# A change to a kernel

A Trainium2 kernel in raw Bass. Each change is traced through the code before it is run; then its result is given, and at the end why.

## The inputs

From the reference program:

~~~python
kernel_name = 'mk_dlrm_tower_d1_rec_r8_851d7a'
~~~

The reference program's inputs, by name, type and shape:

~~~text
dense_ctx: float32 [2048, 16]
ids: int32 [2048, 40]
tbl_0: float32 [1000, 64]
tbl_1: float32 [12500, 64]
tbl_2: float32 [1250, 64]
tbl_3: float32 [1250, 64]
tbl_4: float32 [125000, 64]
tbl_5: float32 [12500, 64]
tbl_6: float32 [12500, 64]
tbl_7: float32 [1000, 64]
tbl_8: float32 [125000, 64]
tbl_9: float32 [12500, 64]
tbl_10: float32 [1000, 64]
tbl_11: float32 [1000, 64]
tbl_12: float32 [1000, 64]
tbl_13: float32 [125000, 64]
tbl_14: float32 [1000, 64]
tbl_15: float32 [1250, 64]
tbl_16: float32 [1250, 64]
tbl_17: float32 [12500, 64]
tbl_18: float32 [1000, 64]
tbl_19: float32 [1250, 64]
tbl_20: float32 [1000, 64]
tbl_21: float32 [1000, 64]
tbl_22: float32 [1250, 64]
tbl_23: float32 [12500, 64]
tbl_24: float32 [1250, 64]
tbl_25: float32 [12500, 64]
tbl_26: float32 [12500, 64]
tbl_27: float32 [1000, 64]
tbl_28: float32 [1250, 64]
tbl_29: float32 [1000, 64]
tbl_30: float32 [1000, 64]
tbl_31: float32 [1000, 64]
tbl_32: float32 [1000, 64]
tbl_33: float32 [1000, 64]
tbl_34: float32 [1000, 64]
tbl_35: float32 [1000, 64]
tbl_36: float32 [1000, 64]
tbl_37: float32 [1000, 64]
tbl_38: float32 [1000, 64]
tbl_39: float32 [1000, 64]
W_top1: float32 [796, 512]
b_top1: float32 [512]
W_top2: float32 [512, 256]
b_top2: float32 [256]
W_top3: float32 [256, 1]
L0_rec_param: float32 [64, 780, 64]
~~~

## The kernel

This version passes the check below.

~~~python
from contextlib import ExitStack
from itertools import product
import concourse.bass as bass
import numpy as np
from concourse import mybir
F32 = mybir.dt.float32
I32 = mybir.dt.int32
ALU = mybir.AluOpType
ACT = mybir.ActivationFunctionType
AX = mybir.AxisListType
P = 128
FIELDS = 40
E = 64
B = 2048
CH = 512
NCH = B // CH
BT = CH // P
DENSE = 16
H1, H2 = 512, 256
DUOS = FIELDS // 2
FIELD_AT = list(range(34, 40)) + list(range(34))
HOT = [0, 1, 2]
WARMING = 5
ACT_ONES = [3, 5, 9, 11, 15]
VOCAB = 1000
PIECES = 8
PIECE = VOCAB // PIECES
MOST = PIECE // 16 * 16
ROWS = 8
ROW_DUOS = [[0, 1, 2, 3], [4, 5, 6, 7]]
KEPT = ROW_DUOS[0] + ROW_DUOS[1]
HALVES = len(ROW_DUOS)
SIDE = ROWS // 2
BATCH = 4
NB = FIELDS * FIELDS // 32
NU = BATCH * NB
class Chunk:
    def __init__(self, second, dve_sums, order, pool_sums=()):
        self.samples = [(m, 0) for m in range(SIDE, DUOS)] + [(m, 1) for m in range(second, DUOS)]
        self.samples.sort()
        self.field_units = []
        for m in range(DUOS):
            done = [d for x, h in self.samples if x == m for d in ROW_DUOS[h]]
            self.field_units += [("full", m, k) for k in range(m) if k not in done]
            if m % 2:
                self.field_units.append(("diag", m - 1, m))
        self.nf = len(self.field_units) // BATCH
        self.ns = len(self.samples)
        self.dve_sums = dve_sums
        self.pool_sums = list(pool_sums)
        self.act_sums = [i for i in range(self.ns) if i not in dve_sums and i not in pool_sums]
        self.batches = []
        for n, x in enumerate(order):
            self.batches.append(("fields" if x == "f" else "samples", order[:n].count(x)))
        self.at = {x: n for n, x in enumerate(self.batches)}
        assert self.batches[-1] == ("fields", self.nf - 1) and order.count("s") == self.ns and len(order) == NB
        self.first = {}
        self.last = {}
        for u in range(NU):
            kind, x = self.batches[u // BATCH]
            used = self.field_units[BATCH * x + u % BATCH][1:] if kind == "fields" else self.samples[x][:1]
            for d in used:
                self.last[d] = u
            for d in range(max(used) + 1):
                self.first.setdefault(d, u)
        self.fgroups = -(-self.nf // 8)
        self.sgroups = -(-self.ns // 8)
        self.groups = [(kind, g) for g in range(4) for kind in ("fields", "samples")]
        self.groups = [x for x in self.groups if x[1] < (self.fgroups if x[0] == "fields" else self.sgroups)]
        ends = [("samples", self.sgroups - 1), ("fields", self.fgroups - 1)]
        self.groups = [x for x in self.groups if x not in ends] + ends
        self.group_no = {x: n for n, x in enumerate(self.groups)}
KINDS = [
    Chunk(second=16, dve_sums=[1, 5, 8, 11, 15, 18], order="ffssfffsffsfsfsffsfsffsfsfsffsfsffsfsfsffsfsffsfsf"),
    Chunk(second=14, dve_sums=[2, 5, 7, 9, 11, 14, 16, 19], order="ffsfsffsfsfsfsfsffsfsfsfsfsfsffsfsfsfsfsffsfsfsfsf"),
    Chunk(second=10, dve_sums=[0, 3, 6, 8, 9, 13, 15], order="ffssfffsssfsfsfsfsfssfsfsfsfsfsffsssfsfsfsfssfsfsf", pool_sums=[17, 19, 22, 24]),
]
KIND_OF = [0, 1, 1, 2]
CHUNKS = [KINDS[x] for x in KIND_OF]
FIELDS_BEFORE = [sum(x.nf for x in CHUNKS[:c]) for c in range(NCH)]
QUADS = BATCH // 2
SLOTS = 16
GROUP_BATCHES = SLOTS // QUADS
PER_GROUP = P // (2 * ROWS)
NG = 7
DENSE_ROW = P - DENSE
for _kind in KINDS:
    assert len(_kind.groups) == NG and 2 * ROWS * _kind.ns <= P * _kind.sgroups - DENSE
ZGROUPS_BEFORE = [sum(x.fgroups for x in CHUNKS[:c]) for c in range(NCH + 1)]
SGROUPS_BEFORE = [sum(x.sgroups for x in CHUNKS[:c]) for c in range(NCH)]
ALL_SGROUPS = [(c, g) for c in range(NCH) for g in range(CHUNKS[c].sgroups)]
SUM_PLACES = 2
RING = 3
PROD = 6
DPROD = 5
APROD = 6
POOL_PROD = 4
POOL_LATE = 10
FOLDS = 5
SLACK = 1
LAYER_BATCHES = (9, 14, 19, 24, 29, 35, 41)
RAW = 4
STAGE = 4
ZS = 9
TURN = 10
LEAD = 12
FIRST_LEAD = 4
SUM_AT = {}
for _c in range(NCH):
    for _b, (_kind, _x) in enumerate(CHUNKS[_c].batches):
        if _kind == "fields" and (_c, _x) != (NCH - 1, CHUNKS[_c].nf - 1):
            _next = CHUNKS[_c].batches[(_b + 1) % NB][0]
            SUM_AT[NU * _c + BATCH * _b + (6 if _next == "samples" else 5)] = (_c, _x)
def apart(at):
    return not any(at - 4 <= x <= at for x in SUM_AT)
AUX_AT = {}
DUO_AT = {}
_at = -TURN
for _c in range(NCH):
    _first = CHUNKS[_c].first
    _early = min(_first[_d] - TURN * _d for _d in range(DUOS))
    for _d in range(DUOS):
        _at = max(_at + TURN - 1, NU * _c + TURN * _d + _early - (LEAD if _c else FIRST_LEAD))
        _at = max(0, min(_at, NU * _c + _first[_d]))
        DUO_AT[_c, _d] = _at
        if _at < NU * _c + _first[_d] - 4:
            DUO_AT[_c, _d] = next((_at + u for u in (0, 1, -1, 2, -2, 3) if apart(_at + u)), _at)
        AUX_AT.setdefault(DUO_AT[_c, _d], []).append(("duo", _c, _d))
def clear(at):
    return not any(at - 5 < x < at + 4 for x in AUX_AT)
def place(at, use):
    AUX_AT.setdefault(next((u for u in range(at, at + 12) if clear(u)), at), []).append(use)
BACK_AT = (3, 5, 6)
for _at, _d in zip(BACK_AT, HOT):
    AUX_AT.setdefault(_at, []).append(("back", 0, _d))
LAYERS = [("h1", 0), ("h1", 1), ("h1", 2), ("h1", 3), ("h2", 0), ("h2", 1), ("y", 0)]
for _c in range(NCH - 1):
    for _b, (_x, _n) in zip(LAYER_BATCHES, LAYERS):
        place(NU * (_c + 1) + BATCH * _b, (_x, _c, _n))
REDUCE_AT = {}
ROOM = {"h1": 5, "h2": 3}
_waiting = []
for _n in range(NCH * NU):
    _c, _u = divmod(_n, NU)
    _kind, _x = CHUNKS[_c].batches[_u // BATCH]
    if _kind == "samples" and _x in CHUNKS[_c].dve_sums:
        _waiting.append((_c, _x, _u % BATCH))
    _room = (_n in SUM_AT) + sum(ROOM.get(x[0], 0) for x in AUX_AT.get(_n + 1, ()))
    if _n == NCH * NU - 1 or len(_waiting) == DPROD:
        _room = max(_room, len(_waiting) if _n == NCH * NU - 1 else 1)
    for _ in range(min(_room, len(_waiting))):
        REDUCE_AT.setdefault(_n, []).append(_waiting.pop(0))
ACT_AT = {}
_at = 0
for _c in range(NCH):
    for _i in CHUNKS[_c].act_sums:
        for _t in range(BATCH):
            _at = max(_at + 3, 4 * (NB * _c + CHUNKS[_c].at["samples", _i] + 1) + 2 * _t + SLACK)
            ACT_AT.setdefault(_at // 4, []).append((_c, _i, _t))
_last = {}
for _n, _sums in ACT_AT.items():
    for _c, _i, _t in _sums:
        _last[_c, _i // PER_GROUP] = max(_last.get((_c, _i // PER_GROUP), 0), BATCH * _n + 6)
for _n, _sums in REDUCE_AT.items():
    for _c, _i, _t in _sums:
        _last[_c, _i // PER_GROUP] = max(_last.get((_c, _i // PER_GROUP), 0), _n + 4)
for _i in CHUNKS[-1].pool_sums:
    _x = NCH - 1, _i // PER_GROUP
    _last[_x] = max(_last.get(_x, 0), NU * (NCH - 1) + BATCH * CHUNKS[-1].at["samples", _i] + 3 + POOL_LATE)
for _c, _g in sorted(_last):
    if (_c, _g) != (NCH - 1, CHUNKS[-1].sgroups - 1):
        place(_last[_c, _g], ("turn", _c, _g))
AUX = [x for at in sorted(AUX_AT) for x in AUX_AT[at]]
AUX_NO = {x: n for n, x in enumerate(AUX)}
PLACE = {}
FREED = {}
_until = []
for _c in range(NCH):
    for _d in range(0, DUOS, 2):
        _free = [n for n, last in enumerate(_until) if last + RING + 1 < DUO_AT[_c, _d]]
        _n = _free[0] if _free else len(_until)
        FREED[_c, _d] = _until[_n] if _free else None
        _until[_n : _n + 1] = [NU * _c + max(CHUNKS[_c].last[_d], CHUNKS[_c].last[_d + 1])]
        PLACE[_c, _d], PLACE[_c, _d + 1] = 2 * _n, 2 * _n + 1
PLACES = 2 * len(_until)
GATHERS = [(_c, _d) for _c in range(NCH) for _d in range(DUOS) if _c or _d not in HOT]
STAGED = [x for x in GATHERS if x[1] not in KEPT]
def pair_index(r, c):
    return r * (2 * FIELDS - 1 - r) // 2 + c - r - 1
def fm_mlp_kernel(nc, dense_t, ids_t, hot_ids, tables, param_b, W1g, b1t, W2t, b2t, W3t, out):
    out_v = out.rearrange("(a n) o -> a (n o)", n=CH)
    with ExitStack() as ctx:
        def sb(name, shape, dt=F32):
            return ctx.enter_context(nc.sbuf_tensor(name, shape, dt))
        def sem(name):
            return ctx.enter_context(nc.semaphore(name))
        ident = sb("ident", [P, P])
        sel = sb("sel", [P, 62])
        idx = sb("idx", [P, NCH, FIELDS, BT], I32)
        kept = sb("kept", [P, 2, HALVES, BT, SIDE * P])
        stage = sb("stage", [P, STAGE, BT, P])
        emb = sb("emb", [P, PLACES, CH])
        raw = sb("raw", [P, RAW, BATCH * P])
        prod = sb("prod", [P, PROD, 2, CH])
        act_prod = sb("act_prod", [P, APROD, 2, CH])
        dve_prod = sb("dve_prod", [P, DPROD, 2, CH])
        sums = sb("sums", [P, BT, SUM_PLACES * P])
        z = sb("z", [P, ZS, CH])
        W1 = sb("W1", [P, NG, H1])
        W2 = sb("W2", [P, H1 // P, H2])
        W3 = sb("W3", [P, H2 // P])
        b1 = sb("b1", [P, H1 // P])
        b2 = sb("b2", [P, H2 // P])
        h1 = sb("h1", [P, H1 // P, CH])
        h2 = sb("h2", [P, H2 // P, CH])
        y_out = h1[0:1, 0, :]
        codes = sb("codes", [P, PIECES])
        less = sb("less", [P, PIECES])
        ring = ctx.enter_context(nc.psum_tensor("ring", [P, RING, 2, CH], F32))
        z_ps = ctx.enter_context(nc.psum_tensor("z_ps", [P, CH], F32))
        aux = ctx.enter_context(nc.psum_tensor("aux", [P, CH], F32))
        first_idx_loaded = sem("first_idx_loaded")
        idx_loaded = sem("idx_loaded")
        ids_loaded = sem("ids_loaded")
        ids_cast = sem("ids_cast")
        ids_zero = sem("ids_zero")
        rows_made = sem("rows_made")
        ids_spread = sem("ids_spread")
        hot_loaded = [sem(f"hot_loaded{i}") for i in range(len(HOT))]
        codes_made = sem("codes_made")
        codes_negated = sem("codes_negated")
        dve_ones = sem("dve_ones")
        act_ones = sem("act_ones")
        act_offs = sem("act_offs")
        act_ids_copied = sem("act_ids_copied")
        hot_used = sem("hot_used")
        consts_loaded = sem("consts_loaded")
        next_W1_loaded = sem("next_W1_loaded")
        consts_made = sem("consts_made")
        ident_zero = sem("ident_zero")
        sel_zero = sem("sel_zero")
        sums_zero = sem("sums_zero")
        pool_waited = sem("pool_waited")
        kept_gathered = [[sem(f"kept_gathered{i}_{j}") for j in range(len(KEPT))] for i in range(2)]
        stage_gathered = [sem(f"stage_gathered{i}") for i in range(STAGE)]
        raw_loaded = [sem(f"raw_loaded{i}") for i in range(RAW)]
        unit_ready = sem("unit_ready")
        prod_done = sem("prod_done")
        act_reduced = sem("act_reduced")
        dve_reduced = sem("dve_reduced")
        pool_folded = sem("pool_folded")
        pool_reduced = sem("pool_reduced")
        group_summed = sem("group_summed")
        z_saved = sem("z_saved")
        dense_loaded = sem("dense_loaded")
        aux_ready = sem("aux_ready")
        aux_saved = sem("aux_saved")
        tail_ready = sem("tail_ready")
        tail_saved = sem("tail_saved")
        stored = sem("stored")
        def staged(c, d):
            if d in KEPT:
                half, at = divmod(KEPT.index(d), SIDE)
                return kept[:, c % 2, half, :, P * at : P * at + P], kept_gathered[c % 2][KEPT.index(d)], (
                    c // 2 - (d in HOT and c % 2 == 0)
                )
            n = STAGED.index((c, d))
            return stage[:, n % STAGE, :, :], stage_gathered[n % STAGE], n // STAGE
        def hot_table(j, side):
            at = j * 2 * CH + side * PIECES * E
            return act_prod.rearrange("p a b n -> p (a b n)")[0:PIECE, at : at + PIECES * E]
        def hot_side(side):
            return slice(E * side, E * side + len(HOT))
        hot_ids_i = h1.bitcast(I32)[:, 2, :]
        hot_ids_f = h1[:, 3, :]
        hot_rows = h1[:, 0, :].rearrange("p (j n) -> p j n", n=P)
        def act_ids(j):
            return dve_prod[0:PIECE, j, 1, :]
        def act_tmp(n):
            return dve_prod[0:PIECE, n % 2, 0, :]
        def spread_id(j, side):
            return ring[:, j, side, :]
        def one_hot(side, k):
            return (kept[0:PIECE, 1, k // BT, k % BT, :], z[0:PIECE, k, :])[side]
        def z_place(c, kind, g):
            return (NG * c + CHUNKS[c].group_no[kind, g]) % ZS
        def z_tenant(c, kind, g):
            return (NG * c + CHUNKS[c].group_no[kind, g] - ZS) // NG
        def sampled(c, i, t):
            if i in CHUNKS[c].pool_sums:
                return BT * CHUNKS[c].pool_sums.index(i) + t
            if i in CHUNKS[c].dve_sums:
                return BT * (sum(len(x.dve_sums) for x in CHUNKS[:c]) + CHUNKS[c].dve_sums.index(i)) + t
            return BT * (sum(len(x.act_sums) for x in CHUNKS[:c]) + CHUNKS[c].act_sums.index(i)) + t
        def dve_group_end(c, g):
            mine = sum(1 for i in CHUNKS[c].dve_sums if i < PER_GROUP * (g + 1))
            return BT * (sum(len(x.dve_sums) for x in CHUNKS[:c]) + mine)
        def act_group_end(c, g):
            mine = sum(1 for i in CHUNKS[c].act_sums if i < PER_GROUP * (g + 1))
            return BT * (sum(len(x.act_sums) for x in CHUNKS[:c]) + mine)
        def pool_group_end(c, g):
            return BT * sum(1 for i in CHUNKS[c].pool_sums if i < PER_GROUP * (g + 1))
        def pool_prod(n):
            half, t = divmod(n % POOL_PROD, 2)
            return kept[:, NCH % 2, half, 2 * t : 2 * t + 2, :]
        def field_prod(c, j, t):
            return prod[:, (BATCH * (FIELDS_BEFORE[c] + j) + t) % PROD, :, :]
        def sums_place(c, g):
            return P * ((SGROUPS_BEFORE[c] + g) % SUM_PLACES)
        def sums_of(c, i):
            at = sums_place(c, i // PER_GROUP) + 2 * ROWS * (i % PER_GROUP)
            return slice(at, at + 2 * ROWS)
        def sums_tenant(c, i):
            n = SGROUPS_BEFORE[c] + i // PER_GROUP - SUM_PLACES
            return ALL_SGROUPS[n] if n >= 0 else None
        def h1_bank(m):
            return ring[:, (NCH * NU - RING + m // 2) % RING, m % 2, :]
        def h2_bank(m):
            return ring[:, (NCH * NU - 1) % RING, m, :]
        block = ctx.enter_context(nc.Block())
        @block.sync
        def _(sp):
            def load_weights(n):
                if n >= RAW:
                    sp.wait_ge(unit_ready, BATCH * (n - RAW + 1))
                sp.dma_start(raw[:, n % RAW, :], param_b[NB * KIND_OF[n // NB] + n % NB]).then_inc(raw_loaded[n % RAW], 16)
            def load_dense(c):
                tenant = z_tenant(c, "samples", CHUNKS[c].sgroups - 1)
                if tenant >= 0:
                    sp.wait_ge(aux_ready, AUX_NO["h1", tenant, H1 // P - 1] + 1)
                else:
                    sp.wait_ge(aux_ready, AUX_NO["duo", 0, HOT[-1]] + 1)
                sp.dma_start(
                    z[DENSE_ROW:, z_place(c, "samples", CHUNKS[c].sgroups - 1), :], dense_t[:, CH * c : CH * c + CH]
                ).then_inc(dense_loaded, 16)
            sp.dma_start(idx[:, 0, :, :], ids_t[:, 0, :, :]).then_inc(first_idx_loaded, 16)
            for side in range(2):
                sp.dma_start(hot_ids_i[hot_side(side)], hot_ids[side]).then_inc(ids_loaded, 16)
            for j, d in enumerate(HOT):
                for side in range(2):
                    whole = tables[2 * d + side].rearrange("(p k) e -> p (k e)", k=PIECES)
                    for at, to in ((0, MOST), (MOST, PIECE)):
                        sp.dma_start(hot_table(j, side)[at:to], whole[at:to]).then_inc(hot_loaded[j], 16)
            for n in range(RAW):
                load_weights(n)
            sp.dma_start(idx[:, 1:, :, :], ids_t[:, 1:, :, :]).then_inc(idx_loaded, 16)
            for n in range(RAW, 3 * RAW):
                load_weights(n)
            sp.dma_start(b1[:], b1t).then_inc(consts_loaded, 16)
            sp.dma_start(b2[:], b2t).then_inc(consts_loaded, 16)
            sp.dma_start(W3[:], W3t).then_inc(consts_loaded, 16)
            sp.dma_start(W1[:], W1g[0]).then_inc(consts_loaded, 16)
            sp.dma_start(W2[:], W2t).then_inc(consts_loaded, 16)
            for n in range(3 * RAW, NCH * NB):
                load_weights(n)
                if n % NB == LAYER_BATCHES[-1]:
                    load_dense(n // NB)
                c = n // NB - 1
                if n % NB == LAYER_BATCHES[-1] and c >= 0 and KIND_OF[c] != KIND_OF[c + 1]:
                    sp.wait_ge(aux_ready, AUX_NO["h1", c, H1 // P - 1] + 1)
                    sp.dma_start(W1[:], W1g[KIND_OF[c + 1]]).then_inc(next_W1_loaded, 16)
        @block.gpsimd
        def _(pool):
            pool.memset(ident[:], 0.0).then_inc(ident_zero, 1)
            pool.wait_ge(ident_zero, 1)
            pool.affine_select(
                out=ident[:], in_=ident[:], compare_op=ALU.not_equal, fill=1.0, base=0, pattern=[[-1, P]],
                channel_multiplier=1,
            ).then_inc(consts_made, 1)
            pool.iota(
                codes[:], pattern=[[1, PIECES]], base=0, channel_multiplier=PIECES, allow_small_or_imprecise_dtypes=True
            ).then_inc(codes_made, 1)
            pool.wait_ge(first_idx_loaded, 16)
            pool.sem_inc(pool_waited, 1)
            for n, (c, d) in enumerate(GATHERS):
                to, landed, times = staged(c, d)
                if n == DUOS - len(HOT):
                    pool.wait_ge(idx_loaded, 16)
                    pool.wait_ge(aux_ready, AUX_NO["duo", 0, HOT[-1]] + 1)
                if d in KEPT:
                    if c >= 2:
                        pool.wait_ge(prod_done, NU * (c - 2) + BATCH * (CHUNKS[c - 2].at["samples", CHUNKS[c - 2].ns - 1] + 1))
                elif STAGED.index((c, d)) >= STAGE:
                    tenant = STAGED[STAGED.index((c, d)) - STAGE]
                    pool.wait_ge(aux_ready, AUX_NO["duo", tenant[0], tenant[1]] + 1)
                for i, (f, t) in enumerate(product((2 * d, 2 * d + 1), range(BT))):
                    if n and i == (0 if c else 1):
                        _, landed_last, times_last = staged(*GATHERS[n - 1])
                        pool.wait_ge(landed_last, 16 * 2 * BT * (times_last + 1))
                        pool.sem_inc(pool_waited, 1)
                    pool.indirect_dma_start(
                        to[:, t, E * (f % 2) : E * (f % 2) + E], None, tables[f],
                        bass.IndirectOffsetOnAxis(ap=idx[:, c, f, t : t + 1], axis=0),
                    ).then_inc(landed, 16)
            for n, (i, t) in enumerate(product(CHUNKS[NCH - 1].pool_sums, range(BT))):
                c = NCH - 1
                pool.wait_ge(aux_ready, AUX_NO["turn", sums_tenant(c, i)[0], sums_tenant(c, i)[1]] + 1)
                pool.wait_ge(prod_done, NU * c + BATCH * CHUNKS[c].at["samples", i] + t + 1)
                part = pool_prod(n).rearrange("p a (j e) -> p (a j) e", e=E)
                half = E // 2
                for fold in range(FOLDS):
                    pool.tensor_tensor(
                        part[:, :, :half], part[:, :, :half], part[:, :, half : 2 * half], ALU.add
                    ).then_inc(pool_folded, 1)
                    pool.wait_ge(pool_folded, FOLDS * n + fold + 1)
                    half //= 2
                pool.tensor_tensor(sums[:, t, sums_of(c, i)], part[:, :, 0], part[:, :, 1], ALU.add).then_inc(
                    pool_reduced, 1
                )
        @block.scalar
        def _(act):
            def save_aux(kind, c, n):
                act.wait_ge(aux_ready, AUX_NO[kind, c, n] + 1)
                if kind == "duo":
                    if n % 2 == 0 and FREED[c, n] is not None:
                        act.wait_ge(prod_done, FREED[c, n] + 1)
                    act.activation(emb[:, PLACE[c, n], :], aux[:], ACT.Copy).then_inc(aux_saved, 1)
                elif kind == "back":
                    act.activation(staged(c, n)[0], aux.rearrange("p (t n) -> p t n", n=P), ACT.Copy).then_inc(aux_saved, 1)
                elif kind == "turn":
                    if z_tenant(c, "samples", n) >= 0:
                        act.wait_ge(aux_ready, AUX_NO["h1", z_tenant(c, "samples", n), H1 // P - 1] + 1)
                    rows = DENSE_ROW if n == CHUNKS[c].sgroups - 1 else P
                    act.activation(z[0:rows, z_place(c, "samples", n), :], aux[0:rows, :], ACT.Copy).then_inc(aux_saved, 1)
                elif kind == "h1":
                    if (c, n) == (0, 0):
                        act.wait_ge(consts_loaded, 16 * 5)
                    elif n == 0:
                        act.wait_ge(stored, 16 * c)
                    act.activation(h1[:, n, :], aux[:], ACT.Relu, bias=b1[:, n : n + 1]).then_inc(aux_saved, 1)
                elif kind == "h2":
                    act.activation(h2[:, n, :], aux[:], ACT.Relu, bias=b2[:, n : n + 1]).then_inc(aux_saved, 1)
                else:
                    act.activation(y_out, aux[0:1, :], ACT.Copy).then_inc(aux_saved, 1)
                    act.wait_ge(aux_saved, AUX_NO[kind, c, n] + 1)
                    act.dma_start(out_v[c : c + 1, :], y_out).then_inc(stored, 16)
            def save_z(c, g):
                act.wait_ge(group_summed, ZGROUPS_BEFORE[c] + g + 1)
                if z_tenant(c, "fields", g) >= 0:
                    act.wait_ge(aux_ready, AUX_NO["h1", z_tenant(c, "fields", g), H1 // P - 1] + 1)
                act.activation(z[:, z_place(c, "fields", g), :], z_ps[:], ACT.Copy).then_inc(z_saved, 1)
            def reduce(c, i, t):
                tenant = sums_tenant(c, i)
                if tenant is None:
                    act.wait_ge(sums_zero, 1)
                else:
                    act.wait_ge(aux_ready, AUX_NO["turn", tenant[0], tenant[1]] + 1)
                act.wait_ge(prod_done, NU * c + BATCH * CHUNKS[c].at["samples", i] + t + 1)
                for j in range(2 * ROWS):
                    at = E * (j % ROWS)
                    part = act_prod[:, sampled(c, i, t) % APROD, j // ROWS, at : at + E]
                    at = sums_of(c, i).start + j
                    op = act.activation(part, part, ACT.Copy, accum_out=sums[:, t, at : at + 1])
                op.then_inc(act_reduced, 1)
            for j in range(len(HOT)):
                act.wait_ge(ids_spread, 2 * j + 2)
                act.activation(act_ids(j), spread_id(j, 1)[0:PIECE], ACT.Copy).then_inc(act_ids_copied, 1)
            act.wait_ge(act_ids_copied, len(HOT))
            act.wait_ge(codes_negated, 1)
            for n in range(len(HOT) * len(ACT_ONES) + 1):
                if n < len(HOT) * len(ACT_ONES):
                    j, m = divmod(n, len(ACT_ONES))
                    k = ACT_ONES[m] // 2
                    if n >= 2:
                        act.wait_ge(act_ones, n - 1)
                    act.activation(act_tmp(n), act_ids(j), ACT.Abs, bias=less[0:PIECE, k : k + 1]).then_inc(act_offs, 1)
                if n == 0:
                    continue
                j, m = divmod(n - 1, len(ACT_ONES))
                i = ACT_ONES[m]
                if j and i == 2 * PIECES - 1:
                    act.wait_ge(aux_ready, AUX_NO["duo", 0, HOT[j - 1]] + 1)
                elif j:
                    act.wait_ge(hot_used, (2 * PIECES - 1) * (j - 1) + i + 1)
                act.wait_ge(act_offs, n)
                act.activation(one_hot(1, i // 2), act_tmp(n - 1), ACT.Relu, bias=1.0, scale=-1.0).then_inc(act_ones, 1)
                if j and m == 0:
                    save_aux("duo", 0, HOT[j - 1])
            for n in range(NCH * NB):
                for x in ACT_AT.get(n, ()):
                    reduce(*x)
                for u in range(BATCH * n, BATCH * n + BATCH):
                    for kind, c, i in AUX_AT.get(u, ()):
                        if (kind, c) != ("duo", 0) or i not in HOT[:-1]:
                            save_aux(kind, c, i)
                    if u in SUM_AT:
                        c, j = SUM_AT[u]
                        if j % GROUP_BATCHES == GROUP_BATCHES - 1 or j == CHUNKS[c].nf - 1:
                            save_z(c, j // GROUP_BATCHES)
            last = NCH - 1
            for n in range(NCH * NB, max(ACT_AT) + 1):
                for x in ACT_AT.get(n, ()):
                    reduce(*x)
            save_z(last, CHUNKS[last].fgroups - 1)
            act.wait_ge(tail_ready, 1)
            act.wait_ge(stored, 16 * last)
            act.activation(
                z[0:DENSE_ROW, z_place(last, "samples", CHUNKS[last].sgroups - 1), :], aux[0:DENSE_ROW, :], ACT.Copy
            ).then_inc(tail_saved, 1)
            for m in range(H1 // P):
                act.wait_ge(tail_ready, 1 + m + 1)
                act.activation(h1[:, m, :], h1_bank(m), ACT.Relu, bias=b1[:, m : m + 1]).then_inc(
                    tail_saved, 1
                )
            for m in range(H2 // P):
                act.wait_ge(tail_ready, 1 + H1 // P + m + 1)
                act.activation(h2[:, m, :], h2_bank(m), ACT.Relu, bias=b2[:, m : m + 1]).then_inc(tail_saved, 1)
            act.wait_ge(tail_ready, 1 + H1 // P + H2 // P + 1)
            act.activation(y_out, aux[0:1, :], ACT.Copy).then_inc(tail_saved, 1)
            act.wait_ge(tail_saved, 1 + H1 // P + H2 // P + 1)
            act.dma_start(out_v[last : last + 1, :], y_out).then_inc(stored, 16)
            act.wait_ge(stored, 16 * NCH)
        @block.vector
        def _(dve):
            def reduce(c, i, t):
                tenant = sums_tenant(c, i)
                if tenant is None:
                    dve.wait_ge(sums_zero, 1)
                else:
                    dve.wait_ge(aux_ready, AUX_NO["turn", tenant[0], tenant[1]] + 1)
                dve.wait_ge(prod_done, NU * c + BATCH * CHUNKS[c].at["samples", i] + t + 1)
                made = dve_prod[:, sampled(c, i, t) % DPROD, :, :].rearrange("p a (j e) -> p (a j) e", e=E)
                dve.tensor_reduce(sums[:, t, sums_of(c, i)], made, AX.X, ALU.add).then_inc(dve_reduced, 1)
            dve.memset(hot_ids_f, 0.0).then_inc(ids_zero, 1)
            dve.wait_ge(consts_made, 1)
            for side in range(2):
                rows = slice(E * side, E * side + E)
                dve.tensor_copy(
                    hot_rows[rows], ident[rows, E * side : E * side + BT].unsqueeze(2).to_broadcast([E, BT, P])
                ).then_inc(rows_made, 1)
            dve.wait_ge(ids_zero, 1)
            dve.wait_ge(ids_loaded, 16 * 2)
            for side in range(2):
                dve.tensor_copy(hot_ids_f[hot_side(side)], hot_ids_i[hot_side(side)]).then_inc(ids_cast, 1)
            dve.memset(sel[:], 0.0).then_inc(sel_zero, 1)
            dve.wait_ge(sel_zero, 1)
            dve.memset(sel[0:E, 30:31], 1.0).then_inc(consts_made, 1)
            dve.memset(sel[E:P, 31:32], 1.0).then_inc(consts_made, 1)
            dve.wait_ge(codes_made, 1)
            dve.tensor_scalar(less[:], codes[:], -1.0, None, ALU.mult).then_inc(codes_negated, 1)
            for j in range(len(HOT)):
                for k, side in product(range(PIECES), range(2)):
                    i = 2 * k + side
                    if i in ACT_ONES:
                        continue
                    if j and i == 2 * PIECES - 1:
                        dve.wait_ge(aux_ready, AUX_NO["duo", 0, HOT[j - 1]] + 1)
                    elif j:
                        dve.wait_ge(hot_used, (2 * PIECES - 1) * (j - 1) + i + 1)
                    if k == 0 and side == 0:
                        dve.wait_ge(ids_spread, 2 * j + 1)
                    elif k == 0:
                        dve.wait_ge(act_ids_copied, j + 1)
                    dve.tensor_scalar(
                        one_hot(side, k), spread_id(j, side)[0:PIECE], codes[0:PIECE, k : k + 1], None, ALU.is_equal
                    ).then_inc(dve_ones, 1)
            dve.memset(sums[:], 0.0).then_inc(sums_zero, 1)
            for n in range(NCH * NU):
                c, u = divmod(n, NU)
                kind, x = CHUNKS[c].batches[u // BATCH]
                t = u % BATCH
                dve.wait_ge(unit_ready, n + 1)
                if kind == "fields":
                    shape, m, k = CHUNKS[c].field_units[BATCH * x + t]
                    if shape == "full":
                        by = emb[:, PLACE[c, k] : PLACE[c, k] + 1, :].to_broadcast([P, 2, CH])
                    else:
                        by = emb[:, PLACE[c, m] : PLACE[c, m] + 2, :]
                    to = field_prod(c, x, t)
                else:
                    by = kept[:, c % 2, CHUNKS[c].samples[x][1], t : t + 1, :].to_broadcast([P, 2, CH])
                    if (c, x, t) == (0, 0, 0):
                        dve.wait_ge(aux_saved, AUX_NO["back", 0, HOT[-1]] + 1)
                    made = sampled(c, x, t)
                    if x in CHUNKS[c].act_sums:
                        if made >= APROD:
                            dve.wait_ge(act_reduced, made - APROD + 1)
                        to = act_prod[:, made % APROD, :, :]
                    elif x in CHUNKS[c].pool_sums:
                        if made >= POOL_PROD:
                            dve.wait_ge(pool_reduced, made - POOL_PROD + 1)
                        to = pool_prod(made)
                    else:
                        if made >= DPROD:
                            dve.wait_ge(dve_reduced, made - DPROD + 1)
                        to = dve_prod[:, made % DPROD, :, :]
                dve.tensor_tensor(to, ring[:, n % RING, :, :], by, ALU.mult).then_inc(prod_done, 1)
                for x in REDUCE_AT.get(n, ()):
                    reduce(*x)
        @block.tensor
        def _(pe):
            def layer1(to, c, m, groups):
                for g in groups:
                    mm = pe.matmul(
                        to, W1[:, g, P * m : P * m + P], z[:, (NG * c + g) % ZS, :], start=(g == 0), stop=(g == NG - 1)
                    )
                return mm
            def layer2(to, m, groups):
                for g in groups:
                    mm = pe.matmul(
                        to, W2[:, g, P * m : P * m + P], h1[:, g, :], start=(g == 0), stop=(g == H1 // P - 1)
                    )
                return mm
            def layer3(to, groups):
                for g in groups:
                    mm = pe.matmul(to, W3[:, g : g + 1], h2[:, g, :], start=(g == 0), stop=(g == H2 // P - 1))
                return mm
            def turn_sums(c, g):
                pe.wait_ge(act_reduced, act_group_end(c, g))
                pe.wait_ge(dve_reduced, dve_group_end(c, g))
                if pool_group_end(c, g):
                    pe.wait_ge(pool_reduced, pool_group_end(c, g))
                for t in range(BT):
                    mm = pe.transpose(aux[:, P * t : P * t + P], sums[:, t, sums_place(c, g) : sums_place(c, g) + P], ident[:])
                return mm
            def spare_bank(kind, c, n):
                no = AUX_NO[kind, c, n]
                if no:
                    pe.wait_ge(aux_saved, no)
                if kind == "duo" and c == 0 and n in HOT:
                    j = HOT.index(n)
                    pe.wait_ge(hot_loaded[j], 16 * 4)
                    for k, side in product(range(PIECES), range(2)):
                        i = 2 * k + side
                        if i in ACT_ONES:
                            pe.wait_ge(act_ones, len(ACT_ONES) * j + ACT_ONES.index(i) + 1)
                        else:
                            before = sum(1 for x in ACT_ONES if x < i)
                            pe.wait_ge(dve_ones, (2 * PIECES - len(ACT_ONES)) * j + i - before + 1)
                        mm = pe.matmul(
                            aux[E * side : E * side + E, :], hot_table(j, side)[:, E * k : E * k + E],
                            one_hot(side, k), start=(k == 0), stop=(k == PIECES - 1),
                        )
                        if (k, side) != (PIECES - 1, 1):
                            mm.then_inc(hot_used, 1)
                elif kind == "duo":
                    source, landed, times = staged(c, n)
                    pe.wait_ge(landed, 16 * 2 * BT * (times + 1))
                    for t in range(BT):
                        mm = pe.transpose(aux[:, P * t : P * t + P], source[:, t, :], ident[:])
                elif kind == "back":
                    for t in range(BT):
                        mm = pe.transpose(
                            aux[:, P * t : P * t + P], emb[:, PLACE[c, n], P * t : P * t + P], ident[:]
                        )
                elif kind == "turn":
                    mm = turn_sums(c, n)
                elif kind == "h1":
                    if n == 0:
                        pe.wait_ge(consts_loaded, 16 * 5)
                        pe.wait_ge(dense_loaded, 16 * (c + 1))
                        if KIND_OF[c]:
                            pe.wait_ge(next_W1_loaded, 16 * KIND_OF[c])
                    mm = layer1(aux[:], c, n, range(NG))
                elif kind == "h2":
                    mm = layer2(aux[:], n, range(H1 // P))
                else:
                    mm = layer3(aux[0:1, :], range(H2 // P))
                mm.then_inc(aux_ready, 1)
            def make_unit(n):
                c, u = divmod(n, NU)
                kind, x = CHUNKS[c].batches[u // BATCH]
                t = u % BATCH
                at = n // BATCH
                if t == 0:
                    pe.wait_ge(raw_loaded[at % RAW], 16 * (at // RAW + 1))
                newest = max([d for d in range(DUOS) if CHUNKS[c].first[d] == u], default=0)
                if newest:
                    pe.wait_ge(aux_saved, AUX_NO["duo", c, newest] + 1)
                if n >= RING:
                    pe.wait_ge(prod_done, n - RING + 1)
                if kind == "fields":
                    shape, m, k = CHUNKS[c].field_units[BATCH * x + t]
                    odd = m if shape == "full" else k
                    w = raw[:, at % RAW, P * t : P * t + P]
                    pe.matmul(ring[:, n % RING, 0, :], w[0:E], emb[0:E, PLACE[c, m], :], start=True, stop=True)
                    pe.matmul(
                        ring[:, n % RING, 1, :], w[E:P], emb[E:P, PLACE[c, odd], :], start=True, stop=True
                    ).then_inc(unit_ready, 1)
                else:
                    columns = emb[:, PLACE[c, CHUNKS[c].samples[x][0]], P * t : P * t + P]
                    pe.matmul(ring[:, n % RING, 0, :], columns[0:E], raw[0:E, at % RAW, :], start=True, stop=True)
                    pe.matmul(
                        ring[:, n % RING, 1, :], columns[E:P], raw[E:P, at % RAW, :], start=True, stop=True
                    ).then_inc(unit_ready, 1)
            def sum_batch(c, j):
                pe.wait_ge(prod_done, NU * c + BATCH * (CHUNKS[c].at["fields", j] + 1))
                g = j // GROUP_BATCHES
                if j % GROUP_BATCHES == 0 and c + g:
                    pe.wait_ge(z_saved, ZGROUPS_BEFORE[c] + g)
                for i in range(QUADS):
                    slot = (QUADS * j + i) % SLOTS
                    for q in range(4):
                        mm = pe.matmul(
                            z_ps[32 * q : 32 * q + 32, :], sel[:, 30 - 2 * slot : 62 - 2 * slot],
                            field_prod(c, j, 2 * i + q // 2)[:, q % 2, :],
                            start=(slot == 0), stop=(slot == SLOTS - 1 or (j == CHUNKS[c].nf - 1 and i == QUADS - 1)),
                        )
                if j % GROUP_BATCHES == GROUP_BATCHES - 1 or j == CHUNKS[c].nf - 1:
                    mm.then_inc(group_summed, 1)
            pe.wait_ge(consts_made, 1)
            for _ in range(WARMING):
                pe.matmul(aux[:, 0:P], ident[:], ident[:], start=True, stop=True)
            pe.wait_ge(rows_made, 2)
            pe.wait_ge(ids_cast, 2)
            for j, side in product(range(len(HOT)), range(2)):
                half = slice(E * side, E * side + E)
                pe.matmul(
                    spread_id(j, side), hot_rows[half, j, :], hot_ids_f[half], start=True, stop=True
                ).then_inc(ids_spread, 1)
            pe.wait_ge(consts_made, 3)
            for n in range(NCH * NU):
                for kind, c, i in AUX_AT.get(n, ()):
                    spare_bank(kind, c, i)
                make_unit(n)
                if n in SUM_AT:
                    sum_batch(*SUM_AT[n])
            last = NCH - 1
            pe.wait_ge(z_saved, ZGROUPS_BEFORE[NCH] - 1)
            pe.wait_ge(aux_saved, len(AUX))
            if KIND_OF[last]:
                pe.wait_ge(next_W1_loaded, 16 * KIND_OF[last])
            for m in range(H1 // P - 1):
                if m == 0:
                    pe.wait_ge(prod_done, NCH * NU - 2)
                elif m == 1:
                    sum_batch(last, CHUNKS[last].nf - 1)
                layer1(h1_bank(m), last, m, range(NG - 2))
            turn_sums(last, CHUNKS[last].sgroups - 1).then_inc(tail_ready, 1)
            m = H1 // P - 1
            layer1(h1_bank(m), last, m, range(NG - 2))
            pe.wait_ge(tail_saved, 1)
            pe.wait_ge(dense_loaded, 16 * NCH)
            for m in range(H1 // P):
                layer1(h1_bank(m), last, m, range(NG - 2, NG)).then_inc(tail_ready, 1)
            for m in range(H2 // P):
                if m == 0:
                    for g in range(H1 // P):
                        pe.wait_ge(tail_saved, 1 + g + 1)
                        mm = layer2(h2_bank(m), m, [g])
                else:
                    mm = layer2(h2_bank(m), m, range(H1 // P))
                mm.then_inc(tail_ready, 1)
            for g in range(H2 // P):
                pe.wait_ge(tail_saved, 1 + H1 // P + g + 1)
                mm = layer3(aux[0:1, :], [g])
            mm.then_inc(tail_ready, 1)
def kernel(**inputs):
    import concourse.bacc as bacc
    from concourse.bass_utils import run_bass_kernel_spmd
    nc = bacc.Bacc("TRN2", target_bir_lowering=False, num_devices=1)
    W = {k: np.asarray(v) for k, v in inputs.items()}
    param = W["L0_rec_param"]
    param_b = np.zeros((len(KINDS), NB, 2, E, BATCH, 2, E), param.dtype)
    W1g = np.zeros((len(KINDS), P, NG, H1), W["W_top1"].dtype)
    def pair(r, c):
        a, b = FIELD_AT[r], FIELD_AT[c]
        return pair_index(min(a, b), max(a, b))
    def of_pair(r, c):
        w = param[:, pair(r, c)]
        return w if FIELD_AT[r] < FIELD_AT[c] else w.T
    for n, b in product(range(len(KINDS)), range(NB)):
        kind, x = KINDS[n].batches[b]
        for i, side in product(range(BATCH), range(2)):
            if kind == "samples":
                for h in range(2):
                    m, half = KINDS[n].samples[x]
                    r, c = 2 * ROW_DUOS[half][i] + h, 2 * m + side
                    param_b[n, b, side, :, i, h] = of_pair(r, c)
                    g, row = divmod(2 * ROWS * x + ROWS * side + 2 * i + h, P)
                    W1g[n, row, KINDS[n].group_no["samples", g]] = W["W_top1"][pair(r, c)]
                continue
            shape, m, k = KINDS[n].field_units[BATCH * x + i]
            q, j = divmod(2 * (BATCH * x + i) + side, 4)
            g, slot = divmod(q, SLOTS)
            for h in range(2):
                row = 32 * j + 2 * slot + h
                if shape == "full":
                    r, c = 2 * k + h, 2 * m + side
                    param_b[n, b, side, :, i, h] = of_pair(r, c)
                elif side == 0 and h == 1:
                    r, c = 2 * m, 2 * m + 1
                    param_b[n, b, side, :, i, h] = of_pair(r, c).T
                elif side == 1 and h == 0:
                    r, c = 2 * k, 2 * k + 1
                    param_b[n, b, side, :, i, h] = of_pair(r, c)
                else:
                    continue
                W1g[n, row, KINDS[n].group_no["fields", g]] = W["W_top1"][pair(r, c)]
    for n, chunk in enumerate(KINDS):
        W1g[n, DENSE_ROW:, chunk.group_no["samples", chunk.sgroups - 1]] = W["W_top1"][-DENSE:]
    ids = W["ids"][:, FIELD_AT]
    hot_fields = [2 * d + side for d in HOT for side in range(2)]
    arrays = {
        "dense_t": np.ascontiguousarray(W["dense_ctx"].T),
        "ids_t": np.ascontiguousarray(ids.reshape(NCH, BT, P, FIELDS).transpose(2, 0, 3, 1)),
        "hot_ids": np.ascontiguousarray(ids[:CH, hot_fields].reshape(CH, len(HOT), 2).transpose(2, 1, 0)),
        "param_b": param_b.reshape(len(KINDS) * NB, P, BATCH * P),
        "W1g": W1g,
        "b1t": np.ascontiguousarray(W["b_top1"].reshape(H1 // P, P).T),
        "W2t": np.ascontiguousarray(W["W_top2"].reshape(H1 // P, P, H2).transpose(1, 0, 2)),
        "b2t": np.ascontiguousarray(W["b_top2"].reshape(H2 // P, P).T),
        "W3t": np.ascontiguousarray(W["W_top3"].reshape(H2 // P, P).T),
    }
    for f in range(FIELDS):
        arrays[f"tbl_{f}"] = np.ascontiguousarray(W[f"tbl_{f}"])
    ap = {
        name: nc.dram_tensor(name, a.shape, mybir.dt.from_np(a.dtype), kind="ExternalInput").ap()
        for name, a in arrays.items()
    }
    out = nc.dram_tensor("out", (B, 1), F32, kind="ExternalOutput").ap()
    tables = [ap[f"tbl_{f}"] for f in FIELD_AT]
    fm_mlp_kernel(
        nc, ap["dense_t"], ap["ids_t"], ap["hot_ids"], tables, ap["param_b"], ap["W1g"], ap["b1t"], ap["W2t"],
        ap["b2t"], ap["W3t"], out,
    )
    r = run_bass_kernel_spmd(nc, [arrays], core_ids=[0])
    return r.results[0]["out"]
~~~

## The check

Each version is built for the chip and then run in the instruction-level simulator with its race detector on. The run must end, and the outputs must be finite and agree with the reference within bounds. A version can fail by a data race, a semaphore race, a deadlock, NaN or inf, wrong values, a read of memory that it has not written, or a refusal by the build. The simulator fills memory that was never written with NaN and refuses most reads of bytes that still belong to an earlier tile. The race detector takes semaphore waits and drains, with what follows from them, as order. Queue order serves between TensorE's matmuls and transposes, except in the row-tile case below; on another engine it does not order a compute instruction's write after an earlier compute instruction's read, whatever the distance. It also counts as data races, when nothing orders them, two engines on one PSUM bank and 32-partition quadrant, reads included; two matmuls from different row tiles of one tiling mode into one bank and quadrant; and two Pool instructions in which different Q7 cores both read or both write the same 16 partitions, the cores being counted from each operand's start partition. A wait on an engine's compute instruction covers its earlier compute instructions. Most reads of SBUF or PSUM bytes last written under another tensor's name are refused, padding included.

## Change 1, to the kernel above

~~~diff
--- before.py
+++ after.py
@@ -133,10 +133,26 @@
 BACK_AT = (3, 5, 6)
 for _at, _d in zip(BACK_AT, HOT):
     AUX_AT.setdefault(_at, []).append(("back", 0, _d))
+PART = 4
 LAYERS = [("h1", 0), ("h1", 1), ("h1", 2), ("h1", 3), ("h2", 0), ("h2", 1), ("y", 0)]
+APART = 3
+REST_AT = {}
+def free_pair(at):
+    return not any(at - 3 < x < at + APART + 3 for x in AUX_AT)
 for _c in range(NCH - 1):
     for _b, (_x, _n) in zip(LAYER_BATCHES, LAYERS):
-        place(NU * (_c + 1) + BATCH * _b, (_x, _c, _n))
+        _at = NU * (_c + 1) + BATCH * _b
+        if _x == "h1":
+            _at = next((u for u in range(_at, _at + 12) if free_pair(u)), None)
+            if _at is None:
+                place(NU * (_c + 1) + BATCH * _b, (_x, _c, _n))
+                continue
+            AUX_AT[_at] = [(_x, _c, _n)]
+            REST_AT[_at + APART] = _c, _n
+            AUX_AT.setdefault(_at + APART, [])
+        else:
+            place(_at, (_x, _c, _n))
+FIRST_PART = {x for x in REST_AT.values()}
 REDUCE_AT = {}
 ROOM = {"h1": 5, "h2": 3}
 _waiting = []
@@ -145,7 +161,8 @@
     _kind, _x = CHUNKS[_c].batches[_u // BATCH]
     if _kind == "samples" and _x in CHUNKS[_c].dve_sums:
         _waiting.append((_c, _x, _u % BATCH))
-    _room = (_n in SUM_AT) + sum(ROOM.get(x[0], 0) for x in AUX_AT.get(_n + 1, ()))
+    _room = (_n in SUM_AT) + 3 * (_n + 1 in REST_AT)
+    _room += sum(3 if x[1:] in FIRST_PART and x[0] == "h1" else ROOM.get(x[0], 0) for x in AUX_AT.get(_n + 1, ()))
     if _n == NCH * NU - 1 or len(_waiting) == DPROD:
         _room = max(_room, len(_waiting) if _n == NCH * NU - 1 else 1)
     for _ in range(min(_room, len(_waiting))):
@@ -651,6 +668,9 @@
                         pe.wait_ge(dense_loaded, 16 * (c + 1))
                         if KIND_OF[c]:
                             pe.wait_ge(next_W1_loaded, 16 * KIND_OF[c])
+                    if (c, n) in FIRST_PART:
+                        layer1(aux[:], c, n, range(PART))
+                        return
                     mm = layer1(aux[:], c, n, range(NG))
                 elif kind == "h2":
                     mm = layer2(aux[:], n, range(H1 // P))
@@ -712,6 +732,8 @@
             for n in range(NCH * NU):
                 for kind, c, i in AUX_AT.get(n, ()):
                     spare_bank(kind, c, i)
+                if n in REST_AT:
+                    layer1(aux[:], *REST_AT[n], range(PART, NG)).then_inc(aux_ready, 1)
                 make_unit(n)
                 if n in SUM_AT:
                     sum_batch(*SUM_AT[n])
~~~

### Trace

**Step 1. Inventory of the diff.**
- Placement hunk: adds `PART = 4`, `APART = 3`, `REST_AT` and `free_pair`. An "h1" entry gets its key at `_at`, and an empty key is reserved at `_at + 3`. If no pair fits, the old `place` is used. `FIRST_PART` lists the split layers.
- Room hunk: `_room` gives 3 before a first part and 3 before a rest part, in place of 5. This moves `REDUCE_AT`.
- `spare_bank` hunk: a split h1 issues groups 0..3 into `aux` and returns without incrementing `aux_ready`.
- PE main loop hunk: after all `spare_bank` calls of unit n, groups 4..6 go into `aux`, with the increment of `aux_ready`.

**Step 2. Operands of the split accumulation.**
`layer1` keeps `start=(g == 0)` and `stop=(g == NG - 1)`, so the first part opens the group and the rest closes it. Units in between write `ring`, and `sum_batch` writes `z_ps`, both in other banks. The Trainium skill's PSUM page says `first_mm` clears bits only in its own bank and written quadrants, so the partial sum survives. The split is sound only while nothing else uses `aux` between the parts.

**Step 3. Can another aux entry land inside a pair?**
`free_pair` protects against keys already present. The "turn" entries are placed later by `place`, whose search is `next((u for u in range(at, at + 12) if clear(u)), at)`. When all 12 candidates fail, it returns `at` without a check. The real positions decide whether that happens.

**Step 4. Duo keys in chunk 1.**
For kind 1, `first` gives d=9: 32, d=10: 42, d=11: 56, d=14: 96, d=16: 128. The minimum of `first - 10d` is -58. The base is 200 + 10d - 58 - 12 = 130 + 10d. Chunk 0 ends at base 124, so chunk 1 starts at 133, 142, 151, 160, then runs in tens: d=13 at 260, d=14 at 270, d=15 at 280, d=16 at 290, d=17 at 300.

`SUM_AT` in kind 1: batches 17, 19, 21, 23 are fields followed by samples, giving 274, 282, 290, 298. Batch 16 is followed by fields, giving 269.
- 270: shifts 0, 1, -1, 2 see 269; shift -2 is free, giving 268.
- 280: 276..280 holds no sum, giving 280.
- 290: 290 and 291 see 290; 289 sees 285..289, which is free, giving 289.
- 300: 298 blocks 300, 301, 299, 302, 298; 303 is free.

The nearby keys are 230, 243, 251, 260, 268, 280, 289, 303, 311, 320.

**Step 5. Layer placement for chunk 0.**
- h1 0 from 236: 234..241 is free. First part 236, rest 239.
- h1 1 from 256: no pair up to 267, since 260 and 268 are too close. The old `place` finds 256 clear, and it stays whole.
- h1 2 from 276: key 280 blocks 276..282. At 283 the test is 280 < x < 289, with no key inside. First part 283, rest 286.
- h1 3 from 296: 294..301 is free. First part 296, rest 299.

Keys are now 280, 283, 286, 289, 296, 299, 303.

**Step 6. Where does the turn of chunk 1, group 0 start?**
Group 0 is samples 0..7. The last act sum is sample 6 at batch 15: times 265, 268, 271, 274, so n = 68 and 4·68 + 6 = 278. Sample 7 is a DVE sum at batch 18, units 272..275. Sample 5 (units 252..255) drained at 254 and 255, the latter with room 5 before the whole h1 at 256. At 274 one of sample 7's entries is popped (272), and 275 joins, leaving three. Units 276..281 give no room, since 280 is only a duo. At 282 the room is 1 for the sum plus 3 for the first part at 283, so all three go. `_last[1, 0]` = max(278, 282 + 4) = 286.

**Step 7. `place(286, ("turn", 1, 0))`.**
`clear(u)` needs no key in u-4..u+3, for u = 286..297.
- 286..290 see 286.
- 291..293 see 289.
- 293..297 see 296.

None is clear. Earlier turns only add keys, so they cannot help. The fallback returns 286. The reserved empty list at 286 receives `("turn", 1, 0)`.

**Step 8. Execution at unit 286.**
PE first runs `spare_bank("turn", 1, 0)`. In sorted order h1 (0, 2) at 283 is the entry just before it, so `pe.wait_ge(aux_saved, no)` requires the save of h1 (0, 2). On the scalar engine that save begins with `act.wait_ge(aux_ready, AUX_NO[kind, c, n] + 1)`. The matching increment is attached only to `layer1(aux[:], *REST_AT[n], range(PART, NG)).then_inc(aux_ready, 1)`, which comes after the `spare_bank` loop in PE's own stream at the same n. PE waits for ACT, ACT waits for PE, and no other instruction increments `aux_ready`. The cycle holds on every schedule.

**Step 9. Does something fail before unit 286?**
The pair at 236/239: ACT stops at the save until PE reaches 239. Sum 238 lies in the window, and it needs products only through batch 8, unit 235. Act sample 3 makes its products at 236..239. These need reductions of products made at least six earlier, from samples 0 and 1, scheduled at 219..228, before ACT's batch 59. No `z_saved` wait in the window depends on a later ACT step. The first pair therefore completes.

**Step 10. Remaining places.**
DVE slots: `len(_waiting) == DPROD` still forces one reduction, so `dve_prod` does not overfill. z tenants still wait for `aux_ready` of the complete h1 3, so early overwrites are ruled out. Chunk 2 repeats the layout: duos 480 and 489, with the pair at 483/486, so the same collision is likely there.

**Step 11. Weighing.**
The forecast is a deadlock at unit 286 in the PE stream, from the turn of chunk 1 group 0 falling on the rest key of h1 (0, 2). It is certain, and no earlier fault was found.

Verdict before the run: it deadlocks (chance of passing: 4 in 100).

### Result

The version deadlocked.

~~~text
DeadlockException: Deadlock detected!
simulate(): machine quiescent with 8 timeline(s) still parked — deadlock:
  Core 0: PE waits for ACT, ACT waits for PE.
  Core 0: PE is stuck at I-11374 (EventSemaphore, just before kernel.py:631): aux_saved (Sem158) is 44 and must be >= 45. ACT I-4316 (Activation, kernel.py:447) would add 1, but ACT is stuck at it; 71 more instructions would add to it.
  Core 0: ACT is stuck at I-4316 (Activation, kernel.py:447): aux_ready (Sem157) is 44 and must be >= 45. PE I-11378 (Matmult, kernel.py:631) would add 1, but comes 4 instructions after I-11374, where PE is stuck; 71 more instructions would add to it.
  Core 0: SP is stuck at I-222 (DMACopy, kernel.py:343): unit_ready (Sem148) is 286 and must be >= 288. PE I-11384 (Matmult, kernel.py:697) would add 1, but comes 9 instructions after I-11374, where PE is stuck; 513 more instructions would add to it.
  Core 0: DVE is stuck at I-8148 (TensorTensor, kernel.py:604): unit_ready (Sem148) is 286 and must be >= 287. PE I-11384 (Matmult, kernel.py:697) would add 1, but comes 9 instructions after I-11374, where PE is stuck; 513 more instructions would add to it.
  Core 0: PL is stuck at I-1691 (EventSemaphore, just before kernel.py:408): aux_ready (Sem157) is 44 and must be >= 47. PE I-11378 (Matmult, kernel.py:631) would add 1, but comes 4 instructions after I-11374, where PE is stuck; 71 more instructions would add to it.
~~~

## Trying a fix

Steps 7 and 8 found this fault: `place` falls back to key 286, the rest key of h1 (0, 2). PE I-11374 needs `aux_saved` 45, ACT I-4316 needs `aux_ready` 45, and I-11378 stands behind PE's wait. The fallback must avoid every pair, keeping the accumulation in `aux` unbroken.

~~~diff
--- before.py
+++ after.py
@@ -130,5 +130,6 @@
     return not any(at - 5 < x < at + 4 for x in AUX_AT)
 def place(at, use):
-    AUX_AT.setdefault(next((u for u in range(at, at + 12) if clear(u)), at), []).append(use)
+    outside = next(u for u in range(at, at + 12) if not any(u <= x <= u + APART for x in REST_AT))
+    AUX_AT.setdefault(next((u for u in range(at, at + 12) if clear(u)), outside), []).append(use)
 BACK_AT = (3, 5, 6)
 for _at, _d in zip(BACK_AT, HOT):
~~~

The fallback skips keys from a first part through its rest, so turn (1, 0) moves from 286 to 287, after the closing increment. The same rule protects later chunks, and `AUX` keeps PE and ACT in one order. Later turns only give reductions more room, and `sums` has two places. The remaining risk is an ACT backlog around a pair in chunk 2 or 3; the recounted chunk 3 schedule shows reductions ahead of each save, so passing is likely. Chance of passing: 88 in 100.

The patched version passed the check.

The run confirms in the simulator that the forecast's order holds to the end; the patched version was not run on a chip. The recount of chunk 3 that the forecast names is not printed; the run shows only that no backlog there ends in a deadlock. The patch cures the fault and keeps the pairs; it gives up only the early slot of a turn that would land in one. "The fallback must avoid every pair" is too strong: the rest key could be shared if the rest call preceded the `spare_bank` loop. "Later turns only give reductions more room" is false: `reduce` waits for the tenant's turn.

## Why change 1 failed

The deciding rule follows from the code's waits: an increment behind a wait in one engine's stream cannot satisfy that wait. Before the change each h1 entry issued all its groups and its increment inside one `spare_bank` call, so the same unchecked fallback in `place` could at worst queue whole entries at one key. By the code's waits a chip would hang on the failing version too; it was not run there.

The trace in hindsight. The trace's forecast was right, by the real cause. Step 7 decided it, by showing all twelve candidates blocked; step 8 gave the cycle.

Step 8 is false in "no other instruction increments `aux_ready`": `mm.then_inc(aux_ready, 1)` in `spare_bank` does so too. The increment that the message names is such a one, on the turn's last transpose in `turn_sums`. By the code all the remaining ones are in PE's stream behind its wait, so the cycle stands.

The first result settles step 9: PE got past the 236/239 pair, since `unit_ready` reached 286. Step 10's second collision in chunk 2, at 483/486, is likely for the failing version but was never reached; in the patched version the fallback skips that rest key as well, and the run ended.

To carry over. When one queued job on a shared bank is split so that its completion increment comes later in the same engine's stream, check that every later placement, fallback included, keeps other users of the bank out of the gap; a use there waits on an increment behind it.
